# A change to a kernel

A Trainium2 kernel in Tile. Each change is traced through the code before it is run; then its result is given, and at the end why.

## The inputs

From the reference program:

~~~python
kernel_name = 'mk_xattn_seq_d2_seqx_r2_98df86'
~~~

The reference program's inputs, by name, type and shape:

~~~text
x: float32 [16, 256, 512]
ctx_1024: float32 [16, 256, 512]
mask_BxSxS2_bk0: bool [16, 256, 256]
L0_xattn_qn_w: float32 [512]
L0_xattn_qn_b: float32 [512]
L0_xattn_cn_w: float32 [512]
L0_xattn_cn_b: float32 [512]
L0_xattn_n2_w: float32 [512]
L0_xattn_n2_b: float32 [512]
L0_xattn_q_w: float32 [512, 512]
L0_xattn_kv_w: float32 [512, 1024]
L0_xattn_proj_w: float32 [512, 512]
L0_xattn_proj_b: float32 [512]
L0_xattn_fc1_w: float32 [512, 2048]
L0_xattn_fc1_b: float32 [2048]
L0_xattn_fc2_w: float32 [2048, 512]
L0_xattn_fc2_b: float32 [512]
L1_xattn_Wq1: float32 [16, 512, 32]
L1_xattn_Wk1: float32 [16, 512, 32]
L1_xattn_Wv1: float32 [16, 512, 32]
L1_xattn_Wq2: float32 [16, 512, 32]
L1_xattn_Wk2: float32 [16, 512, 32]
L1_xattn_Wv2: float32 [16, 512, 32]
L1_xattn_ln1_g: float32 [512]
L1_xattn_ln1_b: float32 [512]
L1_xattn_ln2_g: float32 [512]
L1_xattn_ln2_b: float32 [512]
L1_xattn_ln3_g: float32 [512]
L1_xattn_ln3_b: float32 [512]
L1_xattn_fc1_w: float32 [512, 512]
L1_xattn_fc1_b: float32 [512]
L1_xattn_fc2_w: float32 [512, 512]
L1_xattn_fc2_b: float32 [512]
~~~

## The kernel

This version passes the check below. Parts that the changes do not touch are left out, as marked.

~~~python
import math
from contextlib import ExitStack
import concourse.bass as bass
import concourse.tile as tile
from concourse import mybir
from concourse.bass import ts
from concourse.masks import make_identity
from concourse._compat import with_exitstack
F32 = mybir.dt.float32
F32R = mybir.dt.float32r
U8 = mybir.dt.uint8
BF16 = mybir.dt.bfloat16
# ... lines 13 to 16 left out
DRAM = bass.MemoryType.DRAM
P = 128
B, S, C, H = 16, 256, 512, 16
D = C // H
HID = 4 * C
KC = C // P
HPC = P // D
NB = 2
NT = S // P
G = NB * NT
N = G * P
NG = B // NB
EPS = 1e-5
SC = 1.0 / math.sqrt(D)
NEG = -(2.0**100)
BIG = 3.0e38
PASS = 216.0
T_PASS = 109.0
R3 = 3 * D
@with_exitstack
def kernel_body(ctx: ExitStack, tc: tile.TileContext, a, out):
    nc = tc.nc
    const = ctx.enter_context(tc.tile_pool(name="const", bufs=1))
    psum = ctx.enter_context(tc.tile_pool(name="psum", bufs=1, space=PSUM))
    BANKS = {"mm": 3, "sc": 2, "pt": 2, "z": 1}
    dram = ctx.enter_context(tc.tile_pool(name="resid", bufs=1, space=DRAM))
    ident = const.tile([P, P], F32, name="ident")
# ... lines 44 to 57 left out
    for t, at in ((0, 0), (1, P)):
# ... lines 59 to 83 left out
    cvec = const.tile([P, 4, KC], F32, name="cvec")
    xd = [[dram.tile([N, C], F32, name=f"xd{i}_{g}") for g in range(NG)] for i in range(4)]
    n2 = const.tile([P, 2, KC], F32, name="n2")
    b_fc1 = const.tile([P, HID // P], F32, name="b_fc1")
    m0 = const.tile([P, NG, G], F32, name="m0")
    m1 = const.tile([P, NG, G], F32, name="m1")
# ... lines 90 to 93 left out
    def bcast(dram_row, n):
        return dram_row.to_broadcast([P, n])
    def split(src, dst, bias=None, scale=None):
        if bias is not None:
            nc.scalar.activation(dst[0], src, AF.Identity, bias=bias)
            nc.vector.scalar_tensor_tensor(
                dst[1], src, bias, dst[0].bitcast(F32), ALU.add, ALU.subtract
            )
        elif scale is not None:
            nc.scalar.activation(dst[0], src, AF.Copy, scale=scale)
            nc.vector.scalar_tensor_tensor(
                dst[1], src, scale, dst[0].bitcast(F32), ALU.mult, ALU.subtract
            )
        else:
            nc.scalar.copy(dst[0], src)
            nc.vector.tensor_tensor(dst[1], src, dst[0].bitcast(F32), ALU.subtract)
# ... lines 110 to 115 stand in the diff
            pool,
            stage,
            name,
            kc,
            n,
            c0=0,
            gain=None,
            offset=None,
            form=None,
            small=None,
            tag=None,
        ):
            self.stage = stage
            self.name, self.c0, self.gain, self.offset = name, c0, gain, offset
            self.form, self.raw = form, {}
            tag = tag or f"{name}{c0}"
            self.w = tuple(
                pool.tile([P, kc, n], F32R, tag=f"{tag}_{x}", name=f"{tag}_{x}", bufs=1)
                for x in "hl"
            )
            if form == "col":
                self.b = small.tile([P, n // P], F32, name=f"{tag}_b")
        def load(self, ks, x0=0, n=C):
            at = slice(x0, x0 + n)
            for k in ks:
                h, l = self.w[0][:, k, at], self.w[1][:, k, at]
                raw = self.stage()
                nc.sync.dma_start(
                    out=raw, in_=a[self.name][ts(k, P), self.c0 + x0 : self.c0 + x0 + n]
                )
                self.raw[k] = raw
# ... lines 147 to 157 stand in the diff
                    nc.vector.scalar_tensor_tensor(
                        l, raw, by, h.bitcast(F32), ALU.mult, ALU.subtract
                    )
        def weigh(self, pool):
            self.by_k = None
            for k, raw in self.raw.items():
                self.by_k = weigh(pool, self.by_k, raw, self.offset[:, k : k + 1])
        def shift(self):
            by_k = self.by_k
            if self.form == "row":
                self.b = bank("mm", "ps_b")
                nc.tensor.matmul(self.b, ones.to_broadcast([P, P]), by_k, start=True, stop=True)
            else:
                sum_cols(self.b, by_k)
    def load_weight(*args, **kwargs):
        w = Weight(*args, **kwargs)
        w.load(range(KC))
        return w
    def weigh(pool, total, raw, offset):
        if total is None:
            total = pool.tile([P, 512], F32, tag="by_k", name="by_k", bufs=1)
            nc.gpsimd.tensor_scalar(total, raw, offset, None, ALU.mult)
        else:
# ... lines 181 to 194 stand in the diff
        nc.vector.bn_stats(st, src)
        nc.vector.bn_aggr(mv, st)
        rstd = pool.tile([P, 2], F32, tag="bnrs", name="rstd", bufs=4)
        nc.vector.tensor_scalar(rstd[:, 0:1], mv[:, 1:2], EPS, None, ALU.add)
        nc.gpsimd.tensor_tensor(out=rstd[:, 1:2], in0=rstd[:, 0:1], in1=nhalf, op=ALU.pow)
        return mv[:, 0:1], rstd[:, 1:2]
    def normalize(pool, dst, src):
        mean, rstd = ln_stats(pool, src)
        nc.vector.tensor_scalar(dst, src, mean, rstd, ALU.subtract, ALU.mult)
    def layer_norm(pool, x, gain, offset, pooled=False):
        mean, rstd = ln_stats(pool, x)
        if pooled:
            nc.vector.tensor_scalar(x, x, mean, rstd, ALU.subtract, ALU.mult)
            nc.gpsimd.tensor_tensor(out=x, in0=x, in1=gain, op=ALU.mult)
            nc.gpsimd.tensor_tensor(out=x, in0=x, in1=offset, op=ALU.add)
        else:
            nc.vector.scalar_tensor_tensor(x, x, mean, gain, ALU.subtract, ALU.mult)
            nc.vector.scalar_tensor_tensor(x, x, rstd, offset, ALU.mult, ALU.add)
    def mm3(ps, k, kc, w, x):
        for i, (p, q) in enumerate(((0, 0), (0, 1), (1, 0))):
            nc.tensor.matmul(
                ps, w[p], x[q], start=(k == 0 and i == 0), stop=(k == kc - 1 and i == 2)
            )
    def sbuf(ph, name, bufs, side=None):
        return ph.enter_context(
            tc.tile_pool(name=name, bufs=bufs, side=side, reuse_waits="tile")
        )
    FRONTS = ((0, 1), (2,), (3,), ())
    def bank(tag, name):
        return psum.tile([P, 512], F32, tag=tag, name=name, bufs=BANKS[tag])
    def transposed(dst, src, t, tag="mm"):
        ps = bank(tag, "ps_t").rearrange("p (c n) -> p c n", n=P)
        for c in range(KC):
            nc.tensor.transpose(ps[:, c, :], src[:, ts(c, P)], ident)
        split(ps, (dst[0][:, :, ts(t, P)], dst[1][:, :, ts(t, P)]))
        return 4 * T_PASS
    def pair(pool, tag):
        return tuple(
            pool.tile([P, KC, N], F32R, tag=f"{tag}{i}", name=f"{tag}{i}", bufs=1)
            for i in range(2)
        )
    def drain(stream):
        while True:
            try:
                next(stream)
            except StopIteration as end:
                return end.value
    def project_t(w, c, src, tag="mm"):
        ps = bank(tag, "ps_p")
        kc = src[0].shape[1]
        for k in range(kc):
            mm3(
                ps,
                k,
                kc,
                (w[0][:, k, ts(c, P)], w[1][:, k, ts(c, P)]),
                (src[0][:, k, :], src[1][:, k, :]),
            )
            yield 3 * PASS
        return ps
    def project(w, src, t, tag="mm"):
        ps = bank(tag, "ps_v")
# ... lines 257 to 290 left out
    class Attention:
        UNITS = [(i, c) for i in range(NB) for c in range(KC)]
        COST = NB * H * 950.0
        def __init__(self, pool, scratch, n, biased):
            self.pool, self.scratch = pool, scratch
            self.tiles = [pool.tile([P, 2, HPC, S], F32R, name=f"stack{i}", bufs=1) for i in range(n)]
# ... lines 297 to 308 left out
        def build(self, job, i, c):
            st = self.tiles[self.n_build % len(self.tiles)]
            self.n_build += 1
            for slot, two, one in ((0, 0, 2), (1, 1, 0)):
                d = job.kept[slot, c][:, :, ts(i, S)]
                for s in range(2):
                    at = (two + s) * D
# ... lines 316 to 329 left out
        def scores(self, u, j):
# ... lines 331 to 342 left out
            bias = job.masks(u.i)
            if bias is None:
                nc.vector.tensor_reduce(mn, ps, AX.X, ALU.min)
            for t in range(NT):
                at = slice(job.start[t], job.start[t] + job.width[t])
                if bias is not None:
                    nc.vector.tensor_tensor_reduce(
# ... lines 350 to 352 left out
                        scale=-SC,
# ... lines 354 to 358 left out
                nc.scalar.activation(
# ... lines 360 to 362 left out
                    bias=mn[:, t : t + 1],
                    scale=-1.0,
# ... lines 365 to 367 left out
        def turn(self, u, j):
            job, e = u.job, u.e.pop(j)
            pp = bank("pt", "ps_pt")
            for x, (mc, t) in enumerate(job.spots):
                at = job.start[t] + mc * P
                nc.tensor.transpose(pp[:, ts(x, P)], e[:, at : at + P], ident)
            pt = self.pool.tile([P, NT * S], F32, tag="pts", name="pt", bufs=6)
            n = len(job.spots) * P
            nc.scalar.copy(pt[:, :n], pp[:, :n])
            u.pt.append(pt)
            return len(job.spots) * T_PASS
        def mix(self, u):
# ... lines 380 to 382 left out
            for mc in range(NT):
                w = [t for m, t in job.spots if m == mc]
                x0 = job.spots.index((mc, w[0]))
                for j in range(HPC):
                    nc.tensor.matmul(
# ... lines 388 to 392 left out
                        skip_group_check=True,
# ... lines 394 to 437 left out
    class Job:
        bias = None
# ... lines 440 to 448 left out
    def halves(pool, slot, bufs=1):
        t = pool.tile([P, 2, N], F32R, tag=f"qk{slot}", name=f"qk{slot}", bufs=bufs)
        return t, (t[:, 1 - slot, :], t[:, slot, :])
    def values(pool, w, src, v, tiles, between=()):
        for t in tiles:
            ps = yield from project(w, src, t)
            vt = pool.tile([P, C], F32, tag="v", name="v", bufs=6)
            nc.scalar.copy(vt, ps)
            v.append(vt)
            if t - tiles[0] < len(between):
                yield between[t - tiles[0]]()
    def phase1():
        right, left = ExitStack(), ExitStack()
        wqkv = sbuf(right, "wqkv", 1, "right")
        ins = sbuf(right, "ins1", 1, "right")
        pool = sbuf(left, "work1", 2)
        wo = sbuf(left, "wo", 1)
        scratch = left.enter_context(tc.tile_pool(name="scratch1", bufs=10, space=DRAM))
        att = Attention(pool, scratch, 3, False)
        w = {}
        def stage():
            return pool.tile([P, C], F32, tag="pts", name="wst", bufs=6)
        def load(n):
            by, off = (cvec[:, x, :] for x in ((0, 1) if n == "q" else (2, 3)))
            w[n] = load_weight(
                wqkv,
                stage,
                "q_w" if n == "q" else "kv_w",
                KC,
                C,
                C if n == "v" else 0,
                by,
                off,
                "col",
                wo,
            )
            w[n].weigh(pool)
        def load_o():
            w["o"] = load_weight(wo, stage, "proj_w", KC, C, form="row")
            w["b_o"] = wo.tile([P, C], F32, name="b_o")
            nc.sync.dma_start(out=w["b_o"], in_=bcast(a["proj_b"], C))
            w["o"].offset = w["v"].b
            w["o"].weigh(pool)
# ... lines 492 to 505 stand in the diff
                self.shape(False)
                self.v, self.z = [], {}
            def begin(self):
                if self.g == 0:
                    self.load_mask()
                    for t in range(G):
                        self.mask(t)
                if self.g + 1 < NG:
                    after = jobs[self.g + 1]
                    after.load_mask()
                    att.later += [lambda t=t: after.mask(t) for t in range(G)]
            def load_mask(self):
                self.mk = pool.tile([P, G, S], U8, tag="mk", name="mk", bufs=1)
                nc.sync.dma_start(out=self.mk, in_=of("mask", self.g))
                self.mb = pool.tile([P, G, S], BF16, tag="mb", name="mb")
            def mask(self, t):
                nc.gpsimd.tensor_scalar(self.mb[:, t, :], self.mk[:, t, :], NEG, None, ALU.mult)
            def masks(self, i):
                return [self.mb[:, i * NT + t, :] for t in range(NT)]
            def scale(self, u):
# ... lines 526 to 532 left out
            def finish(self, u):
                if u.i not in self.z:
                    self.z[u.i] = tuple(
                        pool.tile([P, KC, S], F32R, tag=f"z_t{x}", name=f"z_t{x}")
# ... lines 537 to 540 left out
                pr = u.bank[:, S:]
# ... lines 542 to 550 left out
        def normal(g, tag, t):
            x = ins.tile([P, C], F32, tag="xin", name="xin", bufs=4)
            nc.sync.dma_start(out=x, in_=of({"x_t": "x", "c_t": "ctx"}[tag], g)[:, t, :])
            normalize(pool, x, x)
            return x
        def front(g, tag, t, x=None):
            def go():
                if t == 0:
                    inputs[tag] = pair(ins, tag)
                return transposed(inputs[tag], normal(g, tag, t) if x is None else x, t)
            return go
        def residual(g, i):
            while att.done < (g * NB + i + 1) * KC:
                yield None
            for t in range(NT):
                xr = pool.tile([P, C], F32, tag="xr", name="xr")
                at = i * NT + t
                nc.sync.dma_start(out=xr, in_=of("x", g)[:, at, :])
                nc.gpsimd.tensor_tensor(out=xr, in0=xr, in1=w["b_o"], op=ALU.add)
                ps = yield from project(w["o"].w, jobs[g].z[i], t)
                nc.vector.tensor_tensor(xr, ps, xr, ALU.add)
                nc.sync.dma_start(out=xd[0][g][ts(at, P), :], in_=xr)
        def feed(g):
            if g >= 1:
                yield from more_values(g - 1)
            if g >= 2:
                yield from residual(g - 2, 1)
            if g < NG:
                job = jobs[g]
                if g == 0:
                    ready = [normal(g, "x_t", t) for t in range(G)]
                    nc.sync.dma_start(out=cvec, in_=a["attn_vec"])
                    nc.sync.dma_start(out=n2, in_=a["mlp_vec"])
                    nc.sync.dma_start(out=b_fc1, in_=a["fc1_b"])
                    load("q")
                    for t in range(G):
                        yield front(g, "x_t", t, ready[t])()
                for c in range(KC):
                    ps = yield from project_t(w["q"].w, c, inputs["x_t"])
                    if g == 0 and c == 0:
                        w["q"].shift()
                    q, hl = halves(ins, 0)
                    split(ps, hl, w["q"].b[:, c : c + 1])
                    att.keep(job, c, 0, q)
                    for t in FRONTS[c]:
                        yield front(g, "c_t", t)()
                if g == 1:
                    shift_o()
                if g == 0:
                    load("k")
                for c in range(KC):
                    ps = yield from project_t(w["k"].w, c, inputs["c_t"])
                    if g == 0 and c == 0:
                        w["k"].shift()
                    k, hl = halves(ins, 1)
                    split(ps, hl, w["k"].b[:, c : c + 1])
                    att.keep(job, c, 1, k)
# ... lines 608 to 615 stand in the diff
                if g == 0:
                    w["v"].shift()
                    load_o()
            if g >= 1:
                yield from residual(g - 1, 0)
        def more_values(g):
            yield from values(pool, w["v"].w, inputs["c_t"], jobs[g].v, range(NT, G))
        def last():
            yield from more_values(NG - 1)
# ... lines 625 to 634 stand in the diff
            weave(main, Attention.COST, feed(r), (16 * 12 + 8) * PASS)
        weave(main, Attention.COST, last(), (6 * 12 + 32) * PASS)
# ... lines 637 to 728 stand in the diff
            junk, src, 0.0, None, ALU.not_equal, ALU.max, accum_out=m
        )
    def first_token(pool, tok0, q):
        at = pool.tile([P, NB], F32, tag="tok", name="tok")
        nc.vector.tensor_copy(at, q[:, 0 : N : S])
        own = pool.tile([P, NB, NB * HPC], F32, tag="own", name="own")
        nc.vector.tensor_tensor(
            own,
            hmask,
            at.rearrange("p (i n) -> p i n", n=1).to_broadcast([P, NB, NB * HPC]),
            ALU.mult,
        )
        q0 = tok0.pop(0)
        tok0.append(q0)
        split_sb(own, (q0[:, :, : NB * HPC], q0[:, :, D:]))
        return q0
    def lengths(pool, scratch, k, q0, neg):
        ps = bank("pt", "ps_e0")[: D + NB * HPC, :S]
        for i in range(NB):
            for x in range(2):
                nc.tensor.matmul(
                    ps,
                    q0[:, i, :],
                    k[x][:, ts(i, S)],
# ... lines 753 to 755 left out
        bias = pool.tile([NB * HPC, S], F32, tag="lbias", name="lbias")
        nc.vector.tensor_copy(bias, ps[D:])
        nc.vector.tensor_tensor(bias, bias, ps[: NB * HPC], ALU.add)
        n = pool.tile([NB * HPC, 2], F32, tag="n", name="n")
        nc.vector.tensor_scalar(
            bias, bias, 0.0, None, ALU.not_equal, ALU.add, accum_out=n[:, 0:1]
        )
        nc.vector.reciprocal(n[:, 1:2], n[:, 0:1])
        nc.vector.tensor_scalar(n[:, 1:2], n[:, 1:2], 0.0, neg, ALU.mult, ALU.add)
        nc.vector.tensor_scalar(
            bias, cols[: NB * HPC, :], n[:, 0:1], n[:, 1:2], ALU.is_ge, ALU.mult
# ... lines 767 to 770 left out
    def block1(mlp0):
        tables, more = {}, {}
        class Mha(Job):
            def __init__(self, g, cross):
# ... lines 775 to 778 left out
                self.left = len(Attention.UNITS)
            def norm(self, t):
                x, table = self.x[:, t, :], tables["ln2" if self.cross else "ln1"]
                layer_norm(pool, x, table[:, 0, :], table[:, 1, :], True)
                nc.sync.dma_start(
                    out=xd[3 if self.cross else 2][self.g][ts(t, P), :], in_=x
# ... lines 785 to 787 left out
            def scale(self, u):
                rr = u.rr = pool.tile([P, NT, HPC], F32, tag="rr", name="rr")
                nc.vector.reciprocal(rr, u.rs)
                nc.vector.tensor_tensor(
# ... lines 792 to 796 left out
                    ALU.mult,
                )
            def finish(self, u):
                pz = u.bank[:, S:].rearrange("p (t n) -> p t n", n=P)
                for t in range(NT):
                    nc.tensor.transpose(pz[:, t, :], u.zs[:, ts(t, P)], ident)
                zz = pool.tile([P, NT, P], F32, tag="zz", name="zz")
                nc.vector.tensor_tensor(
                    zz.rearrange("p t (j d) -> p t j d", d=D),
                    pz.rearrange("p t (j d) -> p t j d", d=D),
                    u.rr.rearrange("p t (j o) -> p t j o", o=1).to_broadcast([P, NT, HPC, D]),
                    ALU.mult,
                )
                xv = self.x[:, u.i * NT : (u.i + 1) * NT, ts(u.c, P)]
                nc.gpsimd.tensor_tensor(out=xv, in0=xv, in1=zz, op=ALU.add)
                self.left -= 1
                if self.left % KC == 0:
                    for t in range(u.i * NT, (u.i + 1) * NT):
                        att.later.append(lambda t=t: self.norm(t))
# ... lines 816 to 826 stand in the diff
                job.x = x_tile(n)
                job.x_t = inputs("x_t" if job.cross or n % 2 == 0 else "c_t")
            x = job.x[:, t, :]
            nc.sync.dma_start(out=x, in_=xd[2 if job.cross else 1][job.g][ts(t, P), :])
            cost = transposed(job.x_t, x, t)
            if n:
                nonzero(pool, x, job.m[:, t : t + 1])
            return cost
        w = {}
# ... lines 836 to 847 stand in the diff
        att = Attention(pool, scratch, 3, True)
        tok0 = [pool.tile([P, NB, D + NB * HPC], F32R, name=f"tok{i}", bufs=1) for i in range(6)]
        for q0 in tok0:
            nc.gpsimd.memset(q0.bitcast(F32), 0.0)
        def stage():
            return pool.tile([P, C], F32, tag="pts", name="wst", bufs=6)
        f1_b = pool.tile([P, KC], F32, name="f1_b", bufs=1)
        nc.sync.dma_start(out=f1_b, in_=a["f1_b"])
        def norm_table(name, n):
            t = tables[name] = pool.tile([P, 3, C], F32, tag="lnt", name=name)
            nc.sync.dma_start(
                out=t[:, :n].rearrange("p r c -> p (r c)"), in_=bcast(a[name], n * C)
            )
        def context(n, t):
            job = jobs[n]
            if t == 0:
                job.c_t = inputs("c_t")
            cx = pool.tile([P, C], F32, tag="t512", name="cx", bufs=3)
            nc.sync.dma_start(out=cx, in_=of("ctx", job.g)[:, t, :])
            nc.gpsimd.tensor_scalar(cx, cx, job.m[:, t : t + 1], None, ALU.mult)
            return transposed(job.c_t, cx, t)
        def weight(n, x):
# ... lines 870 to 872 left out
            elif n not in (0, NG) or (n == 0 and x == "q"):
                return
            w[x] = Weight(more["wq"] if x == "q" else wkv, stage, name, KC, C, tag=x)
            if n:
                att.later += [lambda k=k: w[x].load([k]) for k in range(KC)]
            else:
                w[x].load(range(KC))
        def more_values(n):
            kv = jobs[n].c_t if jobs[n].cross else jobs[n].x_t
            yield from values(pool, w["v"].w, kv, jobs[n].v, range(NT, G))
        def feed(n):
# ... lines 884 to 891 left out
            for c in range(KC):
                ps = yield from project_t(w["q"].w, c, job.x_t)
                q, hl = halves(pool, 0)
# ... lines 895 to 910 left out
            for c in range(KC):
                ps = yield from project_t(w["k"].w, c, kv)
                k, hl = halves(pool, 1, 2)
# ... lines 914 to 923 left out
            between = [lambda: count(KC - 1), lambda: following(n, 2)]
# ... lines 925 to 930 left out
        xs, x_ts, h_ts = {}, {}, {}
# ... lines 932 to 937 left out
        def up(g, c):
            if c == 0:
                h_ts[g] = inputs("c_t")
            ps = yield from project_t(w["q"].w, c, x_ts[g])
            r = pool.tile([P, N], F32, tag="t512", name="relu", bufs=3)
            nc.scalar.activation(r, ps, AF.Relu, bias=f1_b[:, c : c + 1])
            split_sb(r, (h_ts[g][0][:, c, :], h_ts[g][1][:, c, :]))
        def down(g, t):
            x = xs[g][:, t, :]
            y = pool.tile([P, C], F32, tag="t512", name="y", bufs=3)
            nc.scalar.activation(y, tables["ln3"][:, 2, :], AF.Identity, scale=m0[:, g, t : t + 1])
            nc.gpsimd.tensor_tensor(out=x, in0=x, in1=y, op=ALU.add)
            ps = yield from project(w["k"].w, h_ts[g], t)
            nc.vector.scalar_tensor_tensor(x, ps, m0[:, g, t : t + 1], x, ALU.mult, ALU.add)
            layer_norm(pool, x, tables["ln3"][:, 0, :], tables["ln3"][:, 1, :])
            nc.sync.dma_start(out=out[NB * g + t // NT, ts(t % NT, P), :], in_=x)
# ... lines 954 to 1023 left out
~~~

## The check

Each version is built for the chip and then run in the instruction-level simulator with its race detector on. The run must end, and the outputs must be finite and agree with the reference within bounds. A version can fail by a data race, a semaphore race, a deadlock, NaN or inf, wrong values, a read of memory that it has not written, or a refusal by the build. The simulator fills memory that was never written with NaN and refuses most reads of bytes that still belong to an earlier tile. Tile gives a tile its slot at its first write; tiles of one tag take their slots in the order in which the code first writes them, while other ready work may be reordered; a deadlock over slots is found when the kernel is built.

## Change 1, to the kernel above

~~~diff
--- before.py
+++ after.py
@@ -110,6 +110,9 @@
     def split_sb(src, dst):
         nc.vector.tensor_copy(dst[0], src)
         nc.vector.tensor_tensor(dst[1], src, dst[0].bitcast(F32), ALU.subtract)
+    def split_lazy(src, h, l):
+        nc.scalar.copy(h, src)
+        nc.vector.tensor_tensor(l, src, h.bitcast(F32), ALU.subtract)
     class Weight:
         def __init__(
             self,
@@ -147,11 +150,6 @@
                 if self.gain is None:
                     nc.scalar.copy(h, raw)
                     nc.gpsimd.tensor_tensor(out=l, in0=raw, in1=h.bitcast(F32), op=ALU.subtract)
-                elif self.form is None:
-                    by = self.gain[:, k : k + 1]
-                    nc.gpsimd.tensor_scalar(raw, raw, by, None, ALU.mult)
-                    nc.vector.tensor_copy(h, raw)
-                    nc.gpsimd.tensor_tensor(out=l, in0=raw, in1=h.bitcast(F32), op=ALU.subtract)
                 else:
                     by = self.gain[:, k : k + 1]
                     nc.scalar.activation(h, raw, AF.Identity, scale=by)
@@ -181,14 +179,11 @@
             nc.scalar.activation(raw, raw, AF.Identity, scale=offset)
             nc.gpsimd.tensor_tensor(out=total, in0=total, in1=raw, op=ALU.add)
         return total
-    def sum_cols(b, by_k, first=True):
+    def sum_cols(b, by_k):
         ps = bank("mm", "ps_b")
         for c in range(4):
             nc.tensor.matmul(ps[:, c : c + 1], by_k[:, ts(c, P)], ones, start=True, stop=True)
-        if first:
-            nc.vector.tensor_copy(b, ps[:, 0:4])
-        else:
-            nc.vector.tensor_tensor(b, b, ps[:, 0:4], ALU.add)
+        nc.vector.tensor_copy(b, ps[:, 0:4])
     def ln_stats(pool, src):
         st = pool.tile([P, nc.vector.BN_STATS_DIM], F32, tag="bnst", name="st")
         mv = pool.tile([P, nc.vector.BN_AGGR_DIM], F32, tag="bnmv", name="mv", bufs=4)
@@ -492,14 +487,6 @@
         def shift_o():
             w["o"].shift()
             nc.vector.tensor_tensor(w["b_o"], w["b_o"], w["o"].b, ALU.add)
-        def fc1_offset(x, k):
-            st = pool.tile([P, 512], F32, tag="xr", name="wst")
-            nc.sync.dma_start(out=st, in_=a["fc1_w"][ts(k, P), ts(x, 512)])
-            w["fc1"] = weigh(pool, w["fc1"] if k else None, st, n2[:, 1, k : k + 1])
-            if k < KC - 1:
-                return 0.0
-            sum_cols(b_fc1[:, 4 * x : 4 * x + 4], w["fc1"], False)
-            return 4 * 2 * T_PASS
         class Block0(Job):
             def __init__(self, g):
                 self.g = g
@@ -608,8 +595,6 @@
                     if g + 1 < NG:
                         for t in FRONTS[c]:
                             yield front(g + 1, "x_t", t)()
-                    if 1 <= g <= HID // 512:
-                        yield fc1_offset(g - 1, c)
                 if g == 0:
                     load("v")
                 yield from values(pool, w["v"].w, inputs["c_t"], job.v, range(NT))
@@ -625,10 +610,15 @@
             right.close()
             mlp = w["mlp"] = Mlp0()
             yield from residual(NG - 2, 1)
-            yield from mlp.load_up()
+            for m in range(mlp.EARLY):
+                mlp.weigh(1, m)
+                yield 12 * PASS
             yield from residual(NG - 1, 0)
             for t in range(G):
-                yield mlp.front(0, t, pool, "xr")
+                yield mlp.turn(0, t, mlp.normal(0, t, pool, "xr"))
+            mlp.sums()
+            for i in range(mlp.NP):
+                mlp.operand_up(i)
             yield from residual(NG - 1, 1)
         main = att.stream(jobs)
         for r in range(NG):
@@ -637,92 +627,303 @@
         left.close()
         return w["mlp"]
     class Mlp0:
-        NH = HID // P
+        NM = HID // (2 * P)
+        NS = NM // 2
+        NP = 7
+        EARLY = 2
+        W = 2 * P
+        OPS = {1: (0, 0), 2: (1, 1), 3: (6, 2), 4: (2, 6), 5: (3, 3), 6: (4, 4), 7: (5, 5)}
         def __init__(self):
             self.px = sbuf(ctx, "px", 1, "right")
             self.ins = sbuf(ctx, "ins", 1, "right")
-            self.up_stack = ExitStack()
-            pool = sbuf(self.up_stack, "wfc1", 1, "right")
-            self.fc1 = Weight(pool, self.stage, "fc1_w", KC, HID, 0, n2[:, 0, :])
-            self.x_t, self.x, self.acc, self.hid = {}, {}, {}, {}
-            self.st = self.px.tile([P, G, C], F32, tag="x1", name="wst")
-            self.n_st = 0
-        def stage(self):
-            self.n_st += 1
-            return self.st[:, self.n_st % G, :]
-        def load_up(self):
-            for x0 in range(0, HID, C):
-                for k in range(KC):
-                    self.fc1.load([k], x0)
-                    yield 2 * PASS
-        def front(self, g, t, pool, tag="xn"):
+            self.stack = ExitStack()
+            self.pool = sbuf(self.stack, "stage2", 1, "right")
+            self.w, self.wp, self.raw, self.banks = {}, {}, {}, {}
+            tiles = pair(self.ins, "x_t") + pair(self.ins, "c_t")
+            self.slots = [t[:, i, :] for t in tiles for i in range(KC)]
+            self.hid = [
+                [dram.tile([P, 4 * N], F32, name=f"hid{g}_{s}") for s in range(self.NS)]
+                for g in range(NG)
+            ]
+        def differences(self, a21, a22, a11, a12, out):
+            s1, s2, s3, s4 = out
+            nc.gpsimd.tensor_tensor(out=s1, in0=a21, in1=a22, op=ALU.add)
+            nc.gpsimd.tensor_tensor(out=s3, in0=a11, in1=a21, op=ALU.subtract)
+            nc.vector.tensor_tensor(s2, s1, a11, ALU.subtract)
+            nc.vector.tensor_tensor(s4, a12, s2, ALU.subtract)
+        def weigh(self, way, m):
+            raw = self.pool.tile([P, 4 * 2 * P], F32, tag="wst", name="raw", bufs=3)
+            if way == 1:
+                src = a["fc1_w"][:, ts(m, 2 * P)].rearrange("(k p) c -> p k c", p=P)
+                view = raw.rearrange("p (k c) -> p k c", k=KC)
+                nc.sync.dma_start(out=view, in_=src)
+                b = [[view[:, 2 * k : 2 * k + 2, ts(n, P)] for n in range(2)] for k in range(2)]
+            else:
+                src = a["fc2_w"][ts(m, 2 * P), :].rearrange("(k p) c -> p k c", p=P)
+                view = raw.rearrange("p (k c) -> p k c", k=2)
+                nc.sync.dma_start(out=view, in_=src)
+                b = [[view[:, k, ts(n, 2 * P)] for n in range(2)] for k in range(2)]
+            if m not in self.w or way == 2:
+                if way == 1:
+                    self.wp[m] = sbuf(self.stack, f"w{m}", 1, "right")
+                self.w[m] = tuple(
+                    self.wp[m].tile([P, self.NP, 2 * P], F32R, tag=f"w{x}", name=f"w{m}_{x}")
+                    for x in "hl"
+                )
+            diff = self.pool.tile([P, 4, 2 * P], F32, tag="wst", name="diff", bufs=3)
+            def like(x):
+                return x.rearrange("p (k c) -> p k c", k=2) if way == 1 else x
+            t1, t2, t3, t4 = (like(diff[:, i, :]) for i in range(4))
+            nc.gpsimd.tensor_tensor(out=t1, in0=b[0][1], in1=b[0][0], op=ALU.subtract)
+            nc.gpsimd.tensor_tensor(out=t3, in0=b[1][1], in1=b[0][1], op=ALU.subtract)
+            nc.vector.tensor_tensor(t2, b[1][1], t1, ALU.subtract)
+            nc.vector.tensor_tensor(t4, b[1][0], t2, ALU.subtract)
+            h, l = self.w[m]
+            for i, x in enumerate((b[0][0], b[1][0], b[1][1])):
+                split_lazy(x, like(h[:, i, :]), like(l[:, i, :]))
+            split_lazy(diff, h[:, 3:, :], l[:, 3:, :])
+        def normal(self, g, t, pool, tag="xn"):
+            x = pool.tile([P, C], F32, tag=tag, name="xn")
+            nc.sync.dma_start(out=x, in_=xd[0][g][ts(t, P), :])
+            normalize(pool, x, x)
+            return x
+        def turn(self, g, t, x):
             if t == 0:
-                self.x_t[g] = pair(self.ins, "x_t")
-                self.x[g] = self.px.tile([P, G, C], F32, tag=f"x{g % 2}", name="x")
-            x = self.x[g][:, t, :]
-            nc.sync.dma_start(out=x, in_=xd[0][g][ts(t, P), :])
-            xn = pool.tile([P, C], F32, tag=tag, name="xn")
-            normalize(pool, xn, x)
-            return transposed(self.x_t[g], xn, t, "mm" if t else "z")
-        def up(self, g, k):
-            ps = drain(project_t(self.fc1.w, k, self.x_t[g]))
-            hg = self.pool.tile([P, N], F32, tag="hg", name="hg")
-            nc.scalar.activation(hg, ps, AF.Gelu, bias=b_fc1[:, k : k + 1], scale=1.0)
-            self.hid[g, k] = tuple(
-                self.pool.tile([P, N], F32R, tag=f"hid{i}", name=f"hid{i}", bufs=3)
-                for i in range(2)
+                self.x = self.px.tile([P, KC, N], F32, tag="x0", name="xt")
+            ps = bank("z" if g else "mm", "ps_t").rearrange("p (c n) -> p c n", n=P)
+            for c in range(KC):
+                nc.tensor.transpose(ps[:, c, :], x[:, ts(c, P)], ident)
+            for c in range(KC):
+                to, gain, offset = self.x[:, c, ts(t, P)], n2[:, 0, c : c + 1], n2[:, 1, c : c + 1]
+                if c % 2:
+                    nc.vector.tensor_scalar(to, ps[:, c, :], gain, offset, ALU.mult, ALU.add)
+                else:
+                    nc.scalar.activation(to, ps[:, c, :], AF.Identity, bias=offset, scale=gain)
+            return KC * T_PASS
+        def sums(self):
+            s = self.px.tile([P, 4, 2, self.W], F32, tag="x1", name="sums")
+            b = [
+                [self.x[:, 2 * k : 2 * k + 2, ts(t, self.W)] for k in range(2)] for t in range(2)
+            ]
+            self.differences(b[1][0], b[1][1], b[0][0], b[0][1], [s[:, i] for i in range(4)])
+            self.a = [b[0][0], b[0][1], b[1][1]] + [s[:, i] for i in range(4)]
+        def up_slots(self, i):
+            return [
+                self.slots[8 * x + i].rearrange("p (k n) -> p k n", n=self.W) for x in range(2)
+            ]
+        def operand_up(self, i):
+            split_lazy(self.a[i], *self.up_slots(i))
+        def product_up(self, n, i, tag, first):
+            g, s = divmod(n, self.NS)
+            ao, bo = self.OPS[i]
+            x = self.up_slots(ao)
+            if first:
+                self.banks[n, tag] = bank(tag, f"up_{tag}").rearrange("p (m n) -> p m n", m=2)
+            ps = self.banks[n, tag]
+            for mm in range(2):
+                w = [y[:, bo, :].rearrange("p (k c) -> p k c", k=2) for y in self.w[2 * s + mm]]
+                for k in range(2):
+                    for j, (p, q) in enumerate(((0, 0), (0, 1), (1, 0))):
+                        nc.tensor.matmul(
+                            ps[:, mm, :],
+                            w[p][:, k, :],
+                            x[q][:, k, :],
+                            start=(first and k == 0 and j == 0),
+                            stop=(k == 1 and j == 2),
+                            skip_group_check=True,
+                        )
+            if s == self.NS - 1 and g + 1 < NG:
+                self.operand_up(ao)
+        def flat(self, name):
+            return self.tmp.tile([P, 2, self.W], F32, tag="u", name=name, bufs=4)
+        def up(self, n, between):
+            s = n % self.NS if n < NG * self.NS else None
+            on, after = s is not None, n > 0
+            add = nc.vector.tensor_tensor
+            if on:
+                self.product_up(n, 1, "mm", True)
+                first = self.flat("p1")
+                nc.scalar.copy(first, self.banks[n, "mm"])
+            else:
+                between[0]()
+            if after:
+                p1, u2, ho = self.open
+                self.product_up(n - 1, 4, "sc", False)
+                add(ho[:, :, 0, self.W :], p1, self.banks.pop((n - 1, "sc")), ALU.add)
+                self.gelu(n - 1, ho, 0, slice(self.W, N))
+            if on:
+                self.product_up(n, 6, "sc", True)
+                v2 = self.flat("u2")
+                add(v2, first, self.banks[n, "sc"], ALU.add)
+            else:
+                between[1]()
+            if after:
+                self.product_up(n - 1, 3, "pt", False)
+                add(ho[:, :, 1, : self.W], u2, self.banks.pop((n - 1, "pt")), ALU.add)
+                self.gelu(n - 1, ho, 1, slice(0, N))
+                g, q = divmod(n - 1, self.NS)
+                nc.sync.dma_start(
+                    out=self.hid[g][q], in_=ho.rearrange("p m c n -> p (m c n)")
+                )
+            if not on:
+                return
+            self.product_up(n, 5, "pt", True)
+            between[0]()
+            self.product_up(n, 2, "mm", False)
+            if n % 2:
+                ho = self.px.tile([P, 2, 2, N], F32, tag="x2", name="ho")
+            else:
+                ho = self.up_pool.tile([P, 2, 2, N], F32, tag="ho", name="ho", bufs=1)
+            x = self.banks.pop((n, "mm"))
+            for mm in range(2):
+                self.gelu(n, ho, 0, slice(0, self.W), x[:, mm, :], mm)
+            self.product_up(n, 7, "sc", False)
+            u3 = self.flat("u3")
+            add(u3, first, self.banks[n, "sc"], ALU.add)
+            add(ho[:, :, 1, self.W :], u3, self.banks[n, "pt"], ALU.add)
+            between[1]()
+            self.open = first, v2, ho
+        def gelu(self, n, ho, c, at, src=None, only=None):
+            for mm in range(2) if only is None else (only,):
+                k = 4 * (n % self.NS) + 2 * mm + c
+                to = ho[:, mm, c, at]
+                nc.scalar.activation(
+                    to, to if src is None else src, AF.Gelu, bias=b_fc1[:, k : k + 1], scale=1.0
+                )
+        def hidden(self, n):
+            g, m = divmod(n, self.NM)
+            h = self.pool.tile([P, 2, N], F32, tag="wst", name="h", bufs=3)
+            at = (m % 2) * 2 * N
+            nc.sync.dma_start(
+                out=h.rearrange("p c n -> p (c n)"), in_=self.hid[g][m // 2][:, at : at + 2 * N]
             )
-            split_sb(hg, self.hid[g, k])
-        def down(self, g, k):
-            if k == 0:
-                self.acc[g] = [bank(("pt", "sc")[t % 2], f"acc{t}") for t in range(G)]
+            self.raw[n] = h
+        def down_slots(self, n, i):
+            x = self.slots[8 * (n % 2) + i].rearrange("p (x n) -> p x n", x=2)
+            return x[:, 0, :], x[:, 1, :]
+        def operands_down(self, n):
+            h = self.raw.pop(n)
+            b = [[h[:, k, ts(t, self.W)] for k in range(2)] for t in range(2)]
+            if n % 2 == 0:
+                self.s = self.px.tile([P, 2, 4, self.W], F32, tag="x2", name="sums")
+            s = [self.s[:, n % 2, i, :] for i in range(4)]
+            self.differences(b[1][0], b[1][1], b[0][0], b[0][1], s)
+            for i, x in enumerate([b[0][0], b[0][1], b[1][1]] + s):
+                split_lazy(x, *self.down_slots(n, i))
+        TAGS = {1: "mm", 6: "mm", 2: "mm", 7: "sc", 5: "sc", 4: "pt", 3: "pt"}
+        def product_down(self, n, i):
+            g, m = divmod(n, self.NM)
+            ao, bo = self.OPS[i]
+            if m == 0:
+                self.banks[g, i] = bank(self.TAGS[i], f"down{i}").rearrange(
+                    "p (t c) -> p t c", t=2
+                )
+            ps, x, w = self.banks[g, i], self.down_slots(n, ao), self.w[m]
+            for t in range(2):
+                for j, (p, q) in enumerate(((0, 0), (0, 1), (1, 0))):
+                    nc.tensor.matmul(
+                        ps[:, t, :],
+                        x[p][:, ts(t, P)],
+                        w[q][:, bo, :],
+                        start=(m == 0 and j == 0),
+                        stop=(m == self.NM - 1 and j == 2),
+                        skip_group_check=True,
+                    )
+        def residual(self, g):
+            x = self.px.tile([P, G, C], F32, tag=f"x{g % 2}", name="x")
+            for t in range(G):
+                nc.sync.dma_start(out=x[:, t, :], in_=xd[0][g][ts(t, P), :])
+                nc.gpsimd.tensor_tensor(
+                    out=x[:, t, :], in0=x[:, t, :], in1=self.b_fc2, op=ALU.add
+                )
+            return x
+        def end(self, g, i, x):
+            add, W = nc.vector.tensor_tensor, self.W
+            p = self.banks
+            def block(t, c):
+                return x[:, 2 * t : 2 * t + 2, ts(c, W)]
+            if i == 6:
+                u2 = self.u2 = self.flat("u2")
+                nc.scalar.copy(u2, p[g, 1])
+                add(u2, u2, p[g, 6], ALU.add)
+                add(block(0, 0), block(0, 0), p[g, 1], ALU.add)
+                nc.gpsimd.tensor_tensor(out=block(0, 1), in0=block(0, 1), in1=u2, op=ALU.add)
+            elif i == 2:
+                add(block(0, 0), block(0, 0), p[g, 2], ALU.add)
+            elif i == 7:
+                add(self.u2, self.u2, p[g, 7], ALU.add)
+                nc.gpsimd.tensor_tensor(out=block(1, 1), in0=block(1, 1), in1=self.u2, op=ALU.add)
+                nc.gpsimd.tensor_tensor(out=block(1, 0), in0=block(1, 0), in1=self.u2, op=ALU.add)
+            elif i == 5:
+                add(block(0, 1), block(0, 1), p[g, 5], ALU.add)
+                add(block(1, 1), block(1, 1), p[g, 5], ALU.add)
+            elif i == 4:
+                add(block(1, 0), block(1, 0), p[g, 4], ALU.add)
+            elif i == 3:
+                add(block(0, 1), block(0, 1), p[g, 3], ALU.add)
                 for t in range(G):
-                    x = self.x[g][:, t, :]
-                    nc.gpsimd.tensor_tensor(out=x, in0=x, in1=self.b_fc2, op=ALU.add)
-            hh, hl = self.hid.pop((g, k))
-            w = self.fc2.w
-            for t in range(G):
-                mm3(
-                    self.acc[g][t],
-                    k,
-                    self.NH,
-                    (hh[:, ts(t, P)], hl[:, ts(t, P)]),
-                    (w[0][:, k, :], w[1][:, k, :]),
-                )
-            if k == self.NH - 1:
-                for t in range(G):
-                    x = self.x[g][:, t, :]
-                    nc.vector.tensor_tensor(x, self.acc[g][t], x, ALU.add)
-                    nc.sync.dma_start(out=xd[1][g][ts(t, P), :], in_=x)
+                    nc.sync.dma_start(out=xd[1][g][ts(t, P), :], in_=x[:, t, :])
         def run(self, early, after_up):
+            self.tmp = sbuf(self.stack, "tmp2", 1, "right")
+            left = ExitStack()
+            self.up_pool = pool = sbuf(left, "work2", 2)
+            nothing = [lambda: None, lambda: None]
+            for m in range(self.EARLY, self.NM):
+                self.weigh(1, m)
+            xn = {}
+            for n in range(NG * self.NS):
+                g, s = divmod(n, self.NS)
+                between = list(nothing)
+                if g + 1 < NG:
+                    if s == 0:
+                        for t in range(2):
+                            xn[t] = self.normal(g + 1, t, pool)
+                    elif s <= 2:
+                        def go(t, g=g):
+                            self.turn(g + 1, t, xn.pop(t))
+                            if t < 2:
+                                xn[t + 2] = self.normal(g + 1, t + 2, pool)
+                            if t == G - 1:
+                                self.sums()
+                        between = [lambda t=2 * s - 2 + i: go(t) for i in range(2)]
+                self.up(n, between)
+                if g == NG - 1 and s >= 1:
+                    for m in (2 * s - 2, 2 * s - 1):
+                        self.weigh(2, m)
+            self.down(left, early, after_up)
+        def down(self, left, early, after_up):
+            self.b_fc2 = self.slots[15].bitcast(F32)
+            nc.sync.dma_start(out=self.b_fc2, in_=bcast(a["fc2_b"], C))
+            total = NG * self.NM
+            for n in range(2):
+                self.hidden(n)
+            self.operands_down(0)
+            def product(n, i):
+                self.product_down(n, i)
+            self.up(NG * self.NS, [lambda: product(0, 1), lambda: product(0, 6)])
+            left.close()
+            self.weigh(2, self.NM - 2)
+            self.weigh(2, self.NM - 1)
             load = early()
-            left = ExitStack()
-            wp = sbuf(left, "wfc2", 1)
-            pool = self.pool = sbuf(left, "work2", 2)
-            self.fc2 = Weight(wp, self.stage, "fc2_w", self.NH, C)
-            self.b_fc2 = wp.tile([P, C], F32, name="b_fc2")
-            nc.sync.dma_start(out=self.b_fc2, in_=bcast(a["fc2_b"], C))
-            for g in range(NG):
-                for k in range(self.NH):
-                    if g == 0:
-                        self.fc2.load([k])
-                    elif g == 1 and k == 0:
-                        load(lambda: pool.tile([P, C], F32, tag="xn", name="wst"))
-                    self.up(g, k)
-                    if k == self.NH - 1:
-                        if g + 1 < NG:
-                            for t in range(G):
-                                self.front(g + 1, t, pool)
-                        else:
-                            self.up_stack.close()
-                            after_up()
-                    if k >= 2:
-                        self.down(g, k - 2)
-                    elif k == 0 and g:
-                        self.down(g - 1, self.NH - 1)
-                self.down(g, self.NH - 2)
-            self.down(NG - 1, self.NH - 1)
-            left.close()
+            xs = {0: self.residual(0)}
+            for n in range(total):
+                g, m = divmod(n, self.NM)
+                if n + 2 < total:
+                    self.hidden(n + 2)
+                if n + 1 < total:
+                    self.operands_down(n + 1)
+                if g == 1 and m == 0:
+                    load(lambda: self.tmp.tile([P, C], F32, tag="u", name="wst", bufs=4))
+                if m == 2 and g + 1 < NG:
+                    xs[g + 1] = self.residual(g + 1)
+                for i in (1, 6, 2, 7, 5, 4, 3):
+                    if n or i not in (1, 6):
+                        product(n, i)
+                    if m == self.NM - 1:
+                        self.end(g, i, xs[g])
+                    if n == total - 1 and i in (1, 6, 7, 4):
+                        after_up((1, 6, 7, 4).index(i))
+            self.stack.close()
     def nonzero(pool, src, m):
         junk = pool.tile([P, C], F32, tag="t512", name="junk", bufs=3)
         nc.vector.tensor_scalar(
@@ -816,11 +1017,9 @@
                 return NT * T_PASS
         jobs = [Mha(g, cross) for cross in (False, True) for g in range(NG)]
         def x_tile(n):
-            return (more["x"] if n % 3 == 2 else mlp0.px).tile(
-                [P, G, C], F32, tag=f"x{n % 3}", name="x"
-            )
+            return mlp0.px.tile([P, G, C], F32, tag=f"x{n % 3}", name="x")
         def inputs(tag):
-            return pair(mlp0.ins if tag == "x_t" else more["c_t"], tag)
+            return pair(mlp0.ins, tag)
         def front(n, t):
             job = jobs[n]
             if t == 0:
@@ -836,12 +1035,7 @@
         def early():
             wq = more["wq"] = sbuf(ctx, "wq", 1, "left")
             return lambda stage: w.update(q=load_weight(wq, stage, "w_q1", KC, C, tag="q"))
-        def after_up():
-            more["x"] = sbuf(ctx, "px2", 1, "right")
-            more["c_t"] = sbuf(ctx, "ins2", 1, "right")
-            for t in range(G):
-                front(0, t)
-        mlp0.run(early, after_up)
+        mlp0.run(early, lambda t: front(0, t))
         wkv = sbuf(ctx, "wkv", 1)
         pool = sbuf(ctx, "work3", 2)
         scratch = ctx.enter_context(tc.tile_pool(name="scratch3", bufs=10, space=DRAM))
~~~

### Trace

1. The diff, in order.
- `split_lazy` is added: a scalar copy, then a vector subtract.
- The `form is None` gain branch of `Weight.load` and the `first` flag of `sum_cols` are removed.
- `fc1_offset` and its yield leave phase 1.
- `last()` now calls `mlp.weigh`, `normal`, `turn`, `sums`, `operand_up`.
- `Mlp0` is rewritten as a seven-product scheme. It touches `px` tags `x0`, `x1`, `x2` (one buffer each), the 16 `slots` over the `x_t` and `c_t` pairs, `wst` (3), `u` (4), `ho`, the per-block weight pools, banks `mm`, `sc`, `pt`, `z`, and the DRAM tiles `hid`.
- `x_tile`, `inputs` and `after_up` now use only `mlp0.px` and `mlp0.ins`, with one call per token tile.

2. Constants. HID = 2048, so NM = 8, NS = 4, W = 256; NG = 8, G = 4, N = 512. `up(n, …)` runs for n = 0..31, then once for n = 32 from `down`. There are 64 `down` steps.

3. Removed pieces. The gain branch served only a weight with `gain` and no `form`, which was `fc1`. The q, k, v weights pass "col", and the others shown have no gain. The offset once folded into `b_fc1` is now applied in `turn` through `bias=offset` or `ALU.add`. This closes.

4. Operand legality. `split_lazy` writes SBUF only. The `gpsimd` operands in `differences`, `weigh` and `residual` are SBUF views. `end` gives `gpsimd` only `x` and `u2`, never a bank. Each vector add takes one PSUM input. This closes.

5. Are the `u`, `wst` and bank rings sufficient? In `up`, P1, u2 and u3 take three `u` slots, of which two stay open across the next call. `sc` holds one bank from product 6 through 7 to 4, with 2 buffers; `pt` is the same for 5 and 3. `wst` in `down`: h0 and h1 hold two slots; raw6 takes the third and diff6 takes h0's once `operands_down(0)` has read it. raw7 takes whichever comes free. No cycle shows here.

6. Weight replacement. At g = 7, s = 1, `weigh(2, 0)` and `weigh(2, 1)` reuse the `w0` and `w1` pools. The deferred products 4 and 3 of s = 0 ran inside the `up(n)` just before, so the old tiles have no later reader. Blocks 6 and 7 are replaced after `up(32)`. This closes.

7. The `x0` and `x1` tiles in steady state. `turn(g+1, 0)` first writes `x0` at s = 1. The last `operand_up` for group g, index 2 or 6, runs in `up` at s = 0 through the deferred products. `sums` runs at s = 2. So each older tile's last read precedes the new tile's first write in code. This closes.

8. The `x2` tag in the up loop. `if n % 2: ho = self.px.tile([P, 2, 2, N], F32, tag="x2", …)`. For n = 1 the tile is written by the gelu of product 2, held as `self.open`, and finished in `up(2)`: products 4 and 3 are added in, gelu runs, and the DMA to `hid` follows. The next odd n = 3 takes the tag afterwards. This closes for all n up to 31.

9. The handover, n = 31 to 32. `up(31)` leaves `ho(31)` in `x2`, since 31 is odd. Its remaining accesses lie in `up(32)`: two adds, the gelus, and `nc.sync.dma_start(out=self.hid[g][q], in_=ho…)`. Before that, `down` calls `self.operands_down(0)`, which takes `self.s = self.px.tile([P, 2, 4, self.W], F32, tag="x2", name="sums")`. Can `self.s` get a slot? `px` has one buffer, so its first write, s1 in `differences`, waits until `ho(31)` is released, after that DMA.

10. Does the DMA need anything that waits on `self.s`? It needs `add(ho[:, :, 1, : self.W], u2, …"pt")`, which needs `product_up(31, 3, "pt", False)`. `OPS[3] = (6, 2)`, so that product reads `up_slots(6)`, which is `slots[6]` and `slots[14]`. `operands_down(0)` stands earlier in the code and writes `down_slots(0, i)` = `slots[0 + i]` for i = 0..6. The i = 6 value is `s[3]`, a view of `self.s`. So product 3 has a read-after-write dependency on `split_lazy(s4, slots[6] halves)`.

11. The cycle: s1 (first write of `self.s`) waits for the release of `ho(31)`; the release waits for the `hid[7][3]` DMA; the DMA waits for product 3 of n = 31; product 3 waits for the write of `slots[6]`; that write needs s4, computed from s2 and s1 in `self.s`. Could reordering break it? Every link is a data dependency or the slot itself, so none can be moved. `between[1]`, `product(0, 6)`, also waits on `slots[4]` from `self.s`.

12. Apart from the slots, the same overlap would give wrong data: product 4 of n = 31 (`OPS[4] = (2, 6)`) reads `slots[2]`, already overwritten by a block of `h`.

13. Written bits. `product_up` sets `start=(first and k == 0 and j == 0)` for both mm = 0 and mm = 1, which share one bank (2 × 256 fp32). The Trainium skill's PSUM page says a `first_mm` matmul clears the bits of the whole 2 KiB bank on its quadrants. So mm = 1 clears the bits of mm = 0's columns, and the later `product_up(n, 2, "mm", False)` overwrites P1 there. `product_down` has the same form over t: at m = 1 the t = 0 half drops its m = 0 part. Those are finite wrong values, but they need a run.

14. Space. At the up stage: `px` 24 KiB, `ins` 32, `wst` 12, weights 8 × 14 = 112, `u` 8, `xn` 4, `ho` 8: 200 KiB plus small statistics and constants. After `left.close()` `wq` adds 16 in place of 12, giving 204 KiB. The Trainium skill's SBUF page gives about 208 usable. The constants' lines are partly left out: printed ones are under 1 KiB, so the total cannot be formed. A refusal for space stays possible.

15. `after_up(0)` wants a fourth `mm` bank while banks 1, 6 and 2 are held. Bank 1 is freed by its two reads in `end(g, 6)`, which do not depend on the front, so this closes. `inputs("x_t")` waits for `slots[0..7]`, last read at n = 62, also closed.

16. Weighing. The slot cycle over `x2` is certain on every schedule and is met while building, before the simulator could show the values of steps 12 and 13. A space refusal is the main rival. The forecast is a deadlock.

Verdict before the run: it deadlocks (chance of passing: 3 in 100).

### Result

The version deadlocked.

~~~text
DeadlockException: Deadlock detected!
Tile x_14710 (needed by I-14711, InstDMACopy from kernel.py::835) is waiting for a slot of tag 'x0' of pool 'px' (bufs=1); all of that tag's slots are held by x_14012.
Tile x_15243 (needed by I-15244, InstDMACopy from kernel.py::835) is waiting for a slot of tag 'x1' of pool 'px' (bufs=1); all of that tag's slots are held by x_14159.
Tile sums_13910 (needed by I-13911, InstTensorTensor from kernel.py::650) is waiting for a slot of tag 'x2' of pool 'px' (bufs=1); all of that tag's slots are held by ho_13853.
Tile diff_13979 (needed by I-13980, InstTensorTensor from kernel.py::677) is waiting for a slot of tag 'wst' of pool 'stage2' (bufs=3); all of that tag's slots are held by h_13906, h_13908, raw_13975.
Tile w6_h_13977 (needed by I-13984, InstTensorCopy from kernel.py::114) is waiting for a slot of tag 'wh' of pool 'w6' (bufs=1); all of that tag's slots are held by w6_h_9799.
If the tiles on a line above must be live at the same time, raise bufs= for their tag or give some of them another tag.
  line 1214, in kernel: with tile.TileContext(nc, schedule_with_timeline_sim=True) as tc:
~~~

## Trying a fix

Steps 9 to 12 found it: `sums_13910` waits for `x2`, held by `ho_13853`; the other four lines are downstream. `operands_down(0)` must follow `up(32)`, which frees both `x2` and `slots[2]`, `slots[6]`; products 1 and 6 follow it. Step 13's two `start` flags are mended too.

~~~diff
--- before.py
+++ after.py
@@ -729,5 +729,5 @@
                             w[p][:, k, :],
                             x[q][:, k, :],
-                            start=(first and k == 0 and j == 0),
+                            start=(first and mm == 0 and k == 0 and j == 0),
                             stop=(k == 1 and j == 2),
                             skip_group_check=True,
@@ -826,5 +826,5 @@
                         x[p][:, ts(t, P)],
                         w[q][:, bo, :],
-                        start=(m == 0 and j == 0),
+                        start=(m == 0 and t == 0 and j == 0),
                         stop=(m == self.NM - 1 and j == 2),
                         skip_group_check=True,
@@ -898,8 +898,8 @@
             for n in range(2):
                 self.hidden(n)
+            self.up(NG * self.NS, [lambda: None, lambda: None])
             self.operands_down(0)
             def product(n, i):
                 self.product_down(n, i)
-            self.up(NG * self.NS, [lambda: product(0, 1), lambda: product(0, 6)])
             left.close()
             self.weigh(2, self.NM - 2)
@@ -918,6 +918,5 @@
                     xs[g + 1] = self.residual(g + 1)
                 for i in (1, 6, 2, 7, 5, 4, 3):
-                    if n or i not in (1, 6):
-                        product(n, i)
+                    product(n, i)
                     if m == self.NM - 1:
                         self.end(g, i, xs[g])
~~~

Products 4 and 3 of n = 31 now read their own operands, and `ho` is stored before `self.s` is written, so the cycle is gone. One `start` per bank leaves the other half's bits clear, and that half overwrites on its first write. Pools and tile counts are unchanged. The risks are a second slot cycle near `after_up`, where a fourth `mm` bank is asked for, and the accuracy of the seven-product sums. A pass is more likely than not. Chance of passing: 73 in 100.

The patched version was refused by the build.

~~~text
DOES NOT COMPILE: [INTERNAL_ERROR] [NCC_INLA001] Unhandled exception with message: === BIR verification failed ===
Reason: Instruction output is consumed by FP32r matmult I-9871 but is not rounded to FP32r
Instruction: I-13905
Opcode: DMACopy
Instruction Source: (DMACopy: I-13905)Source Kernel "kernel:"File "kernel.py",line 896
Output index: 0
Argument AP:
Access Pattern: [[2048,128],[1,512]]
Offset: 1536
Memory Location: {c_t1_8832}@SB<0,196576>(128x8192)#Internal DebugInfo: <c_t1_8832||[128, 4, 512]>
[cut]
~~~

### A second try, on top of the first

The run shows that the deadlock is gone: the version was scheduled, and a fault that it hid now shows. `DMACopy` I-13905 writes offset 1536, 512 elements per partition, of `c_t1_8832`. That is block 3 of the second `c_t` tile, so `slots[15]`, where `down` puts `fc2_b` through `self.slots[15].bitcast(F32)`. Matmul I-9871 reads that tile as FP32r. No product names index 7 or 15, so the refusal evidently judges the tile as a whole. The rest of the message is cut. The bias needs a plain F32 tile. Space is tight, so one of the four `u` buffers of `tmp2` is taken: `flat` gives 2 × 256 elements, exactly C. The other printed writes into `slots` go through `split_lazy`, whose outputs are F32R.

~~~diff
--- before.py
+++ after.py
@@ -893,5 +893,5 @@
             self.down(left, early, after_up)
         def down(self, left, early, after_up):
-            self.b_fc2 = self.slots[15].bitcast(F32)
+            self.b_fc2 = self.flat("b_fc2").rearrange("p t c -> p (t c)")
             nc.sync.dma_start(out=self.b_fc2, in_=bcast(a["fc2_b"], C))
             total = NG * self.NM
~~~

The DMA no longer touches an F32R tile, and no pool grows. The bias holds one `u` slot up to `residual(7)`. At its first write `first` and `u2` of n = 31 are open and `u3` can be released, so a slot is there. Later three slots serve one `u2` and the four `wst` loads, each freed by its own split. What remains open is the values, which no run has shown yet, and a further refusal by the build. Chance of passing: 77 in 100.

The patched version passed the check.

The run confirms the reordering, the two `start` flags and the `u` tile together, none of them alone; the patched version was not run on a chip. The patch cures the faults but gives up `product(0, 1)` and `product(0, 6)` as filler in `up(32)` and one `u` buffer. "`operands_down(0)` must follow `up(32)`" is too strong: with the parity at `if n % 2` flipped, only the writes of `slots[2]` and `slots[6]` need to follow.

## Why change 1 failed

The rule that decides the deadlock comes from the check's description and the code: a tile gets its slot at its first write, and a read depends on the writes that stand before it in the code. A last stage of the up phase that is coded after `operands_down(0)` therefore reads down operands. Before the change nothing shared these places: the `fc1` operands lay in `x_t`, the hidden operands in tiles of their own, and no tile of `px` had the tag `x2`.

The second fault's rule comes from the build's own message, here for a DMA from a kernel input: its output, consumed by an FP32r matmul, must be rounded to FP32r. The DMA of `fc2_b` copies plain F32 through a bitcast. No product of `Mlp0` reads that block, which suggests that the refusal goes by the tile. Before the change `b_fc2` was an F32 tile of `wp`.

For the check the patch cures both. Flipping the parity alone would remove the slot wait but leave products 4 and 3 of n = 31 reading down operands (not run).

On a chip. The build stops while the instructions are being ordered, so no program exists and nothing reaches a chip.

The trace in hindsight. Steps 9 to 11 decided it, and they hold. Step 12's overwritten `slots[2]` is real in the code, and the patched version removes it by the late `operands_down(0)`. Step 13's start flags were mended in the same patch and not run alone, so no run shows their effect. Step 14's doubt about space did not come true: the patched version passed with the same pools. Step 4 closed operand legality too early: it did not look at the DMA into `slots[15]` or its dtype, where the build refused the version after the first try.

To carry over. When the tail of one software-pipelined phase runs after the next phase's operand writes, check each deferred read against the reused slots, and check whether those writes need a slot of a tag whose slots the tail still holds. When spare room in an operand tile is reused for other data, check also that its writer suits the dtype that the matmuls read from that tile.
